# Cross-attention kernel: reordering of the score matmuls, rotary projections and deferred probability transposes in the last layer's steps

A Trainium2 kernel in raw Bass, reviewed for correctness before it was run.

## The reference

~~~python
import numpy as np
import jax
import jax.numpy as jnp
def _softmax(x, axis=-1):
    return jax.nn.softmax(x, axis=axis)
def _gelu(x):
    return jax.nn.gelu(x, approximate=True)
def _silu(x):
    return jax.nn.silu(x)
def _sigmoid(x):
    return jax.nn.sigmoid(x)
def _layernorm(x, axis=-1, eps=1e-05):
    m = jnp.mean(x, axis=axis, keepdims=True)
    v = jnp.var(x, axis=axis, keepdims=True)
    return (x - m) / jnp.sqrt(v + eps)
def _scatter_add(tgt, idx, src, axis=0):
    return tgt.at[idx].add(src)
def _segment_sum(src, seg, n):
    return jax.ops.segment_sum(src, seg, n)
kernel_name = 'mk_xattn_seq_d2_seqx_r8_88ffeb'
def setup_inputs(seed: int=0):
    np.random.seed(seed)
    _w = jnp.asarray
    def _rec_inputs():
        import jax
        import jax.numpy as jnp
        _rk = jax.random.key(seed)
        x = -0.0002928 + 1 * jax.random.normal(jax.random.fold_in(_rk, 1), (32, 64, 128), jnp.float32)
        _lenS = 64 - jax.random.randint(jax.random.fold_in(_rk, 7), (32,), 0, max(1, 64 // 4) + 1, jnp.int32)
        _lenS2 = 64 - jax.random.randint(jax.random.fold_in(_rk, 8), (32,), 0, max(1, 64 // 4) + 1, jnp.int32)
        _ctx_1024P = jax.random.normal(jax.random.fold_in(_rk, 11), (32, 16, 128), jnp.float32)
        _ctx_1024c = jax.random.dirichlet(jax.random.fold_in(_rk, 511), 0.3 * jnp.ones((16,), jnp.float32), (32, 64))
        _ctx_1024t = jnp.einsum('bsk,bkd->bsd', _ctx_1024c, _ctx_1024P)
        _ctx_1024t = _ctx_1024t * jax.lax.rsqrt(jnp.mean(jnp.square(_ctx_1024t)) + 1e-12) * 0.953939
        ctx_1024 = -1.39393e-06 + 0.999914 * (_ctx_1024t + 0.3 * jax.random.normal(jax.random.fold_in(_rk, 611), (32, 64, 128), jnp.float32))
        _validS = jnp.arange(64)[None, :] < _lenS[:, None]
        _validS2 = jnp.arange(64)[None, :] < _lenS2[:, None]
        _causal = jnp.tril(jnp.ones((64, 64), dtype=bool))
        mask_BxS2_bf1 = jnp.ones((32, 64), dtype=bool)
        return (x, ctx_1024, mask_BxS2_bf1)
    x, ctx_1024, mask_BxS2_bf1 = _rec_inputs()
    def _L0_xattn_setup():
        import jax, jax.numpy as jnp
        import numpy as np
        import math
        E = 128
        H = 16
        DK = 64
        DV = 64
        B = 2
        S = 256
        NEG_INF = float('-inf')
        def _layer_norm(x, gamma, beta, eps=1e-12):
            mean = x.mean(-1, keepdims=True)
            var = ((x - mean) ** 2).mean(-1, keepdims=True)
            return gamma * (x - mean) / jnp.sqrt(var + eps) + beta
        def _mha(q_in, k_in, v_in, wq, bq, wk, bk, wv, bv, wo, bo, padding_mask, causal):
            Bq, Sq, _ = q_in.shape
            Sk = k_in.shape[1]
            q = (q_in @ wq + bq).reshape(Bq, Sq, H, DK).transpose(0, 2, 1, 3)
            k = (k_in @ wk + bk).reshape(Bq, Sk, H, DK).transpose(0, 2, 1, 3)
            v = (v_in @ wv + bv).reshape(Bq, Sk, H, DV).transpose(0, 2, 1, 3)
            scores = jnp.einsum('bhqd,bhkd->bhqk', q, k)
            if causal:
                causal_mask = jnp.triu(jnp.ones((Sq, Sk), dtype=bool), k=1)
                scores = jnp.where(causal_mask[None, None], NEG_INF, scores)
            if padding_mask is not None:
                scores = jnp.where(padding_mask[:, None, None, :], scores, NEG_INF)
            attn = jax.nn.softmax(scores / math.sqrt(DK), axis=-1)
            attn = jnp.nan_to_num(attn, nan=0.0, posinf=0.0, neginf=0.0)
            out = jnp.einsum('bhqk,bhkd->bhqd', attn, v)
            out = out.transpose(0, 2, 1, 3).reshape(Bq, Sq, H * DV)
            return out @ wo + bo
        key = jax.random.key(seed)
        ks = jax.random.split(key, 24)
        s = 0.02
        def w(i, shape):
            return (s * jax.random.normal(ks[i], shape)).astype(jnp.float32)
        inp = {'input': jax.random.normal(ks[0], (B, S, E), dtype=jnp.float32), 'encoder_output': jax.random.normal(ks[1], (B, S, E), dtype=jnp.float32), 'src_mask': jnp.ones((B, S), dtype=bool), 'trg_mask': jnp.ones((B, S), dtype=bool), 'sa_wq': w(2, (E, H * DK)), 'sa_bq': jnp.zeros((H * DK,), jnp.float32), 'sa_wk': w(3, (E, H * DK)), 'sa_bk': jnp.zeros((H * DK,), jnp.float32), 'sa_wv': w(4, (E, H * DV)), 'sa_bv': jnp.zeros((H * DV,), jnp.float32), 'sa_wo': w(5, (H * DV, E)), 'sa_bo': jnp.zeros((E,), jnp.float32), 'ca_wq': w(6, (E, H * DK)), 'ca_bq': jnp.zeros((H * DK,), jnp.float32), 'ca_wk': w(7, (E, H * DK)), 'ca_bk': jnp.zeros((H * DK,), jnp.float32), 'ca_wv': w(8, (E, H * DV)), 'ca_bv': jnp.zeros((H * DV,), jnp.float32), 'ca_wo': w(9, (H * DV, E)), 'ca_bo': jnp.zeros((E,), jnp.float32), 'ffn_w1': w(10, (E, 4 * E)), 'ffn_b1': jnp.zeros((4 * E,), jnp.float32), 'ffn_w2': w(11, (4 * E, E)), 'ffn_b2': jnp.zeros((E,), jnp.float32), 'ln1_g': jnp.ones((E,), jnp.float32), 'ln1_b': jnp.zeros((E,), jnp.float32), 'ln2_g': jnp.ones((E,), jnp.float32), 'ln2_b': jnp.zeros((E,), jnp.float32), 'ln3_g': jnp.ones((E,), jnp.float32), 'ln3_b': jnp.zeros((E,), jnp.float32)}
        return inp
    _L0_xattn_all = _L0_xattn_setup()
    _L0_xattn_in = {k: v for k, v in _L0_xattn_all.items() if k in ('sa_wq', 'sa_bq', 'sa_wk', 'sa_bk', 'sa_wv', 'sa_bv', 'sa_wo', 'sa_bo', 'ca_wq', 'ca_bq', 'ca_wk', 'ca_bk', 'ca_wv', 'ca_bv', 'ca_wo', 'ca_bo', 'ffn_w1', 'ffn_b1', 'ffn_w2', 'ffn_b2', 'ln1_g', 'ln1_b', 'ln2_g', 'ln2_b', 'ln3_g', 'ln3_b')}
    del _L0_xattn_all
    def _L1_xattn_setup():
        import jax, jax.numpy as jnp
        import numpy as np
        NUM_HEADS = 16
        HEAD_DIM = 64
        D_MODEL = 128
        ROPE_BASE = 10000.0
        def rope(x):
            B, S, H, D = x.shape
            inv_freq = 1.0 / ROPE_BASE ** (jnp.arange(0, D, 2, dtype=jnp.float32) / D)
            t = jnp.arange(S, dtype=jnp.float32)
            freqs = jnp.einsum('s,d->sd', t, inv_freq)
            cos = jnp.cos(freqs)[None, :, None, :]
            sin = jnp.sin(freqs)[None, :, None, :]
            x1, x2 = (x[..., 0::2], x[..., 1::2])
            r1 = x1 * cos - x2 * sin
            r2 = x2 * cos + x1 * sin
            out = jnp.stack([r1, r2], axis=-1).reshape(B, S, H, D)
            return out.astype(x.dtype)
        key = jax.random.key(seed)
        ks = jax.random.split(key, 8)
        B, Sq, Skv = (4, 128, 256)
        d = D_MODEL
        hd = NUM_HEADS * HEAD_DIM
        scale = 1.0 / np.sqrt(d)
        return {'decoder_query': jax.random.normal(ks[0], (B, Sq, d), jnp.float32), 'encoder_key_value': jax.random.normal(ks[1], (B, Skv, d), jnp.float32), 'mask': jnp.ones((B, Skv), dtype=bool), 'Wq': jax.random.normal(ks[2], (d, hd), jnp.float32) * scale, 'Wk': jax.random.normal(ks[3], (d, hd), jnp.float32) * scale, 'Wv': jax.random.normal(ks[4], (d, hd), jnp.float32) * scale, 'Wo': jax.random.normal(ks[5], (hd, d), jnp.float32) * (1.0 / np.sqrt(hd)), 'ln_gamma': jnp.ones((d,), jnp.float32), 'ln_beta': jnp.zeros((d,), jnp.float32)}
    _L1_xattn_all = _L1_xattn_setup()
    _L1_xattn_in = {k: v for k, v in _L1_xattn_all.items() if k in ('Wq', 'Wk', 'Wv', 'Wo', 'ln_gamma', 'ln_beta')}
    del _L1_xattn_all
    return {'x': x, 'ctx_1024': ctx_1024, 'mask_BxS2_bf1': mask_BxS2_bf1, 'L0_xattn_sa_wq': _L0_xattn_in['sa_wq'], 'L0_xattn_sa_bq': _L0_xattn_in['sa_bq'], 'L0_xattn_sa_wk': _L0_xattn_in['sa_wk'], 'L0_xattn_sa_bk': _L0_xattn_in['sa_bk'], 'L0_xattn_sa_wv': _L0_xattn_in['sa_wv'], 'L0_xattn_sa_bv': _L0_xattn_in['sa_bv'], 'L0_xattn_sa_wo': _L0_xattn_in['sa_wo'], 'L0_xattn_sa_bo': _L0_xattn_in['sa_bo'], 'L0_xattn_ca_wq': _L0_xattn_in['ca_wq'], 'L0_xattn_ca_bq': _L0_xattn_in['ca_bq'], 'L0_xattn_ca_wk': _L0_xattn_in['ca_wk'], 'L0_xattn_ca_bk': _L0_xattn_in['ca_bk'], 'L0_xattn_ca_wv': _L0_xattn_in['ca_wv'], 'L0_xattn_ca_bv': _L0_xattn_in['ca_bv'], 'L0_xattn_ca_wo': _L0_xattn_in['ca_wo'], 'L0_xattn_ca_bo': _L0_xattn_in['ca_bo'], 'L0_xattn_ffn_w1': _L0_xattn_in['ffn_w1'], 'L0_xattn_ffn_b1': _L0_xattn_in['ffn_b1'], 'L0_xattn_ffn_w2': _L0_xattn_in['ffn_w2'], 'L0_xattn_ffn_b2': _L0_xattn_in['ffn_b2'], 'L0_xattn_ln1_g': _L0_xattn_in['ln1_g'], 'L0_xattn_ln1_b': _L0_xattn_in['ln1_b'], 'L0_xattn_ln2_g': _L0_xattn_in['ln2_g'], 'L0_xattn_ln2_b': _L0_xattn_in['ln2_b'], 'L0_xattn_ln3_g': _L0_xattn_in['ln3_g'], 'L0_xattn_ln3_b': _L0_xattn_in['ln3_b'], 'L1_xattn_Wq': _L1_xattn_in['Wq'], 'L1_xattn_Wk': _L1_xattn_in['Wk'], 'L1_xattn_Wv': _L1_xattn_in['Wv'], 'L1_xattn_Wo': _L1_xattn_in['Wo'], 'L1_xattn_ln_gamma': _L1_xattn_in['ln_gamma'], 'L1_xattn_ln_beta': _L1_xattn_in['ln_beta']}
def reference(x, ctx_1024, mask_BxS2_bf1, L0_xattn_sa_wq, L0_xattn_sa_bq, L0_xattn_sa_wk, L0_xattn_sa_bk, L0_xattn_sa_wv, L0_xattn_sa_bv, L0_xattn_sa_wo, L0_xattn_sa_bo, L0_xattn_ca_wq, L0_xattn_ca_bq, L0_xattn_ca_wk, L0_xattn_ca_bk, L0_xattn_ca_wv, L0_xattn_ca_bv, L0_xattn_ca_wo, L0_xattn_ca_bo, L0_xattn_ffn_w1, L0_xattn_ffn_b1, L0_xattn_ffn_w2, L0_xattn_ffn_b2, L0_xattn_ln1_g, L0_xattn_ln1_b, L0_xattn_ln2_g, L0_xattn_ln2_b, L0_xattn_ln3_g, L0_xattn_ln3_b, L1_xattn_Wq, L1_xattn_Wk, L1_xattn_Wv, L1_xattn_Wo, L1_xattn_ln_gamma, L1_xattn_ln_beta):
    import jax
    import jax.numpy as jnp
    def _L0_xattn_ref(input, encoder_output, src_mask, trg_mask, sa_wq, sa_bq, sa_wk, sa_bk, sa_wv, sa_bv, sa_wo, sa_bo, ca_wq, ca_bq, ca_wk, ca_bk, ca_wv, ca_bv, ca_wo, ca_bo, ffn_w1, ffn_b1, ffn_w2, ffn_b2, ln1_g, ln1_b, ln2_g, ln2_b, ln3_g, ln3_b):
        import jax, jax.numpy as jnp
        import numpy as np
        import math
        E = 128
        H = 16
        DK = 64
        DV = 64
        B = 2
        S = 256
        NEG_INF = float('-inf')
        def _layer_norm(x, gamma, beta, eps=1e-12):
            mean = x.mean(-1, keepdims=True)
            var = ((x - mean) ** 2).mean(-1, keepdims=True)
            return gamma * (x - mean) / jnp.sqrt(var + eps) + beta
        def _mha(q_in, k_in, v_in, wq, bq, wk, bk, wv, bv, wo, bo, padding_mask, causal):
            Bq, Sq, _ = q_in.shape
            Sk = k_in.shape[1]
            q = (q_in @ wq + bq).reshape(Bq, Sq, H, DK).transpose(0, 2, 1, 3)
            k = (k_in @ wk + bk).reshape(Bq, Sk, H, DK).transpose(0, 2, 1, 3)
            v = (v_in @ wv + bv).reshape(Bq, Sk, H, DV).transpose(0, 2, 1, 3)
            scores = jnp.einsum('bhqd,bhkd->bhqk', q, k)
            if causal:
                causal_mask = jnp.triu(jnp.ones((Sq, Sk), dtype=bool), k=1)
                scores = jnp.where(causal_mask[None, None], NEG_INF, scores)
            if padding_mask is not None:
                scores = jnp.where(padding_mask[:, None, None, :], scores, NEG_INF)
            attn = jax.nn.softmax(scores / math.sqrt(DK), axis=-1)
            attn = jnp.nan_to_num(attn, nan=0.0, posinf=0.0, neginf=0.0)
            out = jnp.einsum('bhqk,bhkd->bhqd', attn, v)
            out = out.transpose(0, 2, 1, 3).reshape(Bq, Sq, H * DV)
            return out @ wo + bo
        residual = input
        sa = _mha(input, input, input, sa_wq, sa_bq, sa_wk, sa_bk, sa_wv, sa_bv, sa_wo, sa_bo, trg_mask, causal=True)
        x = _layer_norm(sa + residual, ln1_g, ln1_b)
        residual = x
        ca = _mha(x, encoder_output, encoder_output, ca_wq, ca_bq, ca_wk, ca_bk, ca_wv, ca_bv, ca_wo, ca_bo, src_mask, causal=False)
        x = _layer_norm(ca + residual, ln2_g, ln2_b)
        residual = x
        h = jax.nn.relu(x @ ffn_w1 + ffn_b1)
        x = _layer_norm(h @ ffn_w2 + ffn_b2 + residual, ln3_g, ln3_b)
        return x
    def _L1_xattn_ref(decoder_query, encoder_key_value, mask, Wq, Wk, Wv, Wo, ln_gamma, ln_beta):
        import jax, jax.numpy as jnp
        import numpy as np
        NUM_HEADS = 16
        HEAD_DIM = 64
        D_MODEL = 128
        ROPE_BASE = 10000.0
        def rope(x):
            B, S, H, D = x.shape
            inv_freq = 1.0 / ROPE_BASE ** (jnp.arange(0, D, 2, dtype=jnp.float32) / D)
            t = jnp.arange(S, dtype=jnp.float32)
            freqs = jnp.einsum('s,d->sd', t, inv_freq)
            cos = jnp.cos(freqs)[None, :, None, :]
            sin = jnp.sin(freqs)[None, :, None, :]
            x1, x2 = (x[..., 0::2], x[..., 1::2])
            r1 = x1 * cos - x2 * sin
            r2 = x2 * cos + x1 * sin
            out = jnp.stack([r1, r2], axis=-1).reshape(B, S, H, D)
            return out.astype(x.dtype)
        B, Sq, d = decoder_query.shape
        Skv = encoder_key_value.shape[1]
        H, Dh = (NUM_HEADS, HEAD_DIM)
        q = (decoder_query @ Wq).reshape(B, Sq, H, Dh)
        k = (encoder_key_value @ Wk).reshape(B, Skv, H, Dh)
        v = (encoder_key_value @ Wv).reshape(B, Skv, H, Dh)
        q = rope(q)
        k = rope(k)
        q = q.transpose(0, 2, 1, 3) * (1.0 / jnp.sqrt(jnp.asarray(Dh, q.dtype)))
        k = k.transpose(0, 2, 1, 3)
        v = v.transpose(0, 2, 1, 3)
        scores = jnp.einsum('bhqd,bhkd->bhqk', q, k)
        m = mask[:, None, None, :]
        scores = jnp.where(m, scores, jnp.asarray(-1000000000.0, scores.dtype))
        attn = jax.nn.softmax(scores, axis=-1)
        out = jnp.einsum('bhqk,bhkd->bqhd', attn, v).reshape(B, Sq, H * Dh)
        out = out @ Wo
        x = decoder_query + out
        mu = jnp.mean(x, axis=-1, keepdims=True)
        var = jnp.var(x, axis=-1, keepdims=True)
        y = (x - mu) * jax.lax.rsqrt(var + 0.001) * ln_gamma + ln_beta
        return y
    x = _L0_xattn_ref(x, ctx_1024, mask_BxS2_bf1, mask_BxS2_bf1, L0_xattn_sa_wq, L0_xattn_sa_bq, L0_xattn_sa_wk, L0_xattn_sa_bk, L0_xattn_sa_wv, L0_xattn_sa_bv, L0_xattn_sa_wo, L0_xattn_sa_bo, L0_xattn_ca_wq, L0_xattn_ca_bq, L0_xattn_ca_wk, L0_xattn_ca_bk, L0_xattn_ca_wv, L0_xattn_ca_bv, L0_xattn_ca_wo, L0_xattn_ca_bo, L0_xattn_ffn_w1, L0_xattn_ffn_b1, L0_xattn_ffn_w2, L0_xattn_ffn_b2, L0_xattn_ln1_g, L0_xattn_ln1_b, L0_xattn_ln2_g, L0_xattn_ln2_b, L0_xattn_ln3_g, L0_xattn_ln3_b)
    x = _L1_xattn_ref(x, ctx_1024, mask_BxS2_bf1, L1_xattn_Wq, L1_xattn_Wk, L1_xattn_Wv, L1_xattn_Wo, L1_xattn_ln_gamma, L1_xattn_ln_beta)
    return x
_drawn_inputs = setup_inputs
def setup_inputs(seed=0):
    import zlib
    import numpy as np
    out = dict(_drawn_inputs(seed))
    spreads = {'L0_xattn_sa_bq': (0.0, 0.8),
     'L0_xattn_sa_bk': (0.0, 0.8),
     'L0_xattn_sa_bv': (0.0, 0.1),
     'L0_xattn_sa_bo': (0.0, 0.1),
     'L0_xattn_ca_bq': (0.0, 0.8),
     'L0_xattn_ca_bk': (0.0, 0.8),
     'L0_xattn_ca_bv': (0.0, 0.1),
     'L0_xattn_ca_bo': (0.0, 0.1),
     'L0_xattn_ffn_b1': (0.0, 0.27),
     'L0_xattn_ffn_b2': (0.0, 0.1),
     'L0_xattn_ln1_g': (1.0, 0.2),
     'L0_xattn_ln1_b': (0.0, 0.1),
     'L0_xattn_ln2_g': (1.0, 0.2),
     'L0_xattn_ln2_b': (0.0, 0.1),
     'L0_xattn_ln3_g': (1.0, 0.2),
     'L0_xattn_ln3_b': (0.0, 0.1),
     'L1_xattn_ln_gamma': (1.0, 0.2),
     'L1_xattn_ln_beta': (0.0, 0.1)}
    factors = {'L0_xattn_sa_wq': 8.0, 'L0_xattn_sa_wk': 8.0, 'L0_xattn_ca_wq': 8.0, 'L0_xattn_ca_wk': 8.0}
    for name, (base, spread) in spreads.items():
        noise = np.random.default_rng([zlib.crc32(name.encode()), seed]).standard_normal(out[name].shape)
        drawn = base * np.exp(spread * noise) if base else spread * noise
        out[name] = jnp.asarray(drawn.astype(out[name].dtype))
    for name, factor in factors.items():
        out[name] = (out[name] * factor).astype(out[name].dtype)
    return out
~~~

## The kernel before

This version passed the check below.

Parts that the change does not touch are left out, as marked.

~~~python
from contextlib import ExitStack
import numpy as np
import concourse.bass as bass
from concourse import mybir
ALU = mybir.AluOpType
ACT = mybir.ActivationFunctionType
F32 = mybir.dt.float32
F32R = mybir.dt.float32r
BF16 = mybir.dt.bfloat16
AX_X = mybir.AxisListType.X
B, S, E = 32, 64, 128
H, D = 16, 64
PAIRS = H // 2
UNITS = B // 2
CU = 2
CT = CU * 128
LAYERS = 3
N = LAYERS * UNITS
FFN = 512
FC = FFN // 128
HALF = PAIRS // 2
NEG = -1.0e30
BANKS = 4
FIRST, END = -2, N + 2
def projected(u):
    g = u // 2 + 1
    return g if g < N // 2 else None
def ffn_chunk(u):
    g = (u - 5) // 2
    return g if u % 2 and UNITS // 2 <= g < UNITS else None
def attends(u):
    return 0 <= u < N
def turns(u):
    return 0 <= u - 1 < N
def finishes(u):
    return 0 <= u - 2 < N
def rotary(u):
    return projected(u) is not None and projected(u) * 2 // UNITS == 2
def split_heads(u):
    return 2 * UNITS <= u < N
def heads_in_ring(u):
    return finishes(u) and u >= 2 * UNITS
def turned_in(u):
    return projected(u + 1) if u % 2 else projected(u)
def turn_in_step(g):
    return 2 * g - 3 if by_head(2 * g - 2) else 2 * g - 2
def split_in(u):
    g = projected(u + 1)
    return g if u % 2 and g is not None and g * CU < 2 * UNITS else None
def by_head(u):
    return attends(u) and rotary(u)
def defers(u):
    return by_head(u) and u > 2 * UNITS - 1
def turned_by(u):
    return "AA" if by_head(u) or u >= N - 2 else "DD"
def rest_by_scalar(u):
    return by_head(u) and by_head(u + 1)
def gain_step(f):
    return f + 1 if f >= 2 * UNITS - 3 else f
def gained(u):
    return next((f for f in (u - 1, u) if ffn_chunk(f) is not None and gain_step(f) == u), None)
def fills(u):
    heads = [("O", b, "D" if u >= N and b else "A") for b in range(2)] if heads_in_ring(u) else []
    turn_in = [("T", 0, "AD")] if u % 2 == 0 and UNITS <= 2 * (u // 2 + 1) and projected(u) is not None and not by_head(u) else []
    values = [("V", j, "A") for j in range(2)] if attends(u) else []
    probabilities = [("P", j, turned_by(u)[j]) for j in range(2)] if turns(u) and not defers(u) else []
    deferred = [("PP", j, "A") for j in range(2)] if defers(u - 1) else []
    result = [("Y", 0, "D")] if finishes(u) else []
    project = []
    if projected(u) is not None:
        name = "K" if u % 2 else "Q"
        for j in range(4):
            project.append((name + "r", j, "D") if rotary(u) else (name, j, ("AAAD" if u == FIRST else "ADAD" if u < 0 else "AAAA")[j]))
    next_in = [("T", 0, "AD")] if u % 2 and by_head(u + 1) else []
    if by_head(u):
        ffn = [("FT", 0, "AD")], [("F1", 0, "A"), ("F1", 1, "A")], [("F2", 0, "D")]
        into, inside, outof = ffn if ffn_chunk(u) is not None else ([], [], [])
        return deferred + into + project[:2] + heads + project[2:] + values + inside + result + outof + probabilities + next_in
    if ffn_chunk(u) is not None:
        return [("FT", 0, "AD")] + values + probabilities + [("F1", 0, "A"), ("F1", 1, "A")] + project + [("F2", 0, "D")] \
            + result + next_in
    if u == N - 2:
        return deferred + values + heads + probabilities + result
    if u % 2:
        return heads + values + probabilities + project + result
    return deferred + heads + turn_in + values + probabilities + project[:3] + result + project[3:]
class Tally:
    def __init__(self, events):
        self.events = {u: [tuple(e) for e in events(u)] for u in range(FIRST, END)}
    def before(self, u):
        return sum(len(self.events[v]) for v in range(FIRST, u))
    def at(self, u, *event):
        return self.before(u) + self.events[u].index(event) + 1
FILL = Tally(lambda u: [(n, j) for n, j, _ in fills(u)])
EMPTY_A = Tally(lambda u: [(n, j) for n, j, who in fills(u) if "A" in who])
EMPTY_D = Tally(lambda u: [(n, j) for n, j, who in fills(u) if "D" in who])
ALL_FILLS = [(u, n, j, who) for u in range(FIRST, END) for n, j, who in fills(u)]
SCORED = Tally(lambda u: [()] if attends(u) else [])
SHIFTED = Tally(lambda u: [(0,), (1,)] if attends(u) and not by_head(u) else [])
EXPED = Tally(lambda u: [(0,), (1,)] if attends(u) else [])
NORMED = Tally(lambda u: ([(0,)] if rest_by_scalar(u) else [(0,), (1,)]) if attends(u) else [])
NORMED_REST = Tally(lambda u: [()] if rest_by_scalar(u) else [])
WEIGHTED = Tally(lambda u: [()] if finishes(u) and not heads_in_ring(u) else [])
HEADED = Tally(lambda u: [(0,), (1,)] if finishes(u) and not heads_in_ring(u) else [])
def by_vector(u):
    return u == END - 1
def vector_steps(u):
    steps = []
    for name, at, *of in vector_order(u):
        if name == "max":
            steps += [("max", at)] + ([("eighth",)] if by_head(u) and not split_heads(u) and at else [])
        elif name == "sum":
            steps += [("sum",), ("recip",)] + ([] if split_heads(u) else [("rinv",)])
        elif name == "fstat":
            steps += [("fstat", 0), ("fstat", 1), ("fmv", 0), ("fmv", 1)]
        elif name in ("fgain", "fout"):
            steps += [(name, 0), (name, 1)]
        elif name == "empty" and fills(of[0] if of else u)[at][0] == "Y":
            y = of[0] if of else u
            steps += [("stat", y), ("mv", y)] + ([("gain",), ("out",)] if by_vector(u) else [])
    return steps
LN_STEPS = ["eps", "rstd", "mr", "scaled", "norm", "gain"]
def residual_steps(u):
    return [("rbias",), ("rbo",), ("res",)] if finishes(u) and u - 2 < 2 * UNITS else []
PSTEP = Tally(lambda u: residual_steps(u)
              + ([("fres",)] if ffn_chunk(u) is not None else [])
              + ([(n, 0) for n in (LN_STEPS[:2] if by_vector(u) else LN_STEPS + ["out"])] if finishes(u) else [])
              + ([("feps",), ("frstd",)] if ffn_chunk(u) is not None else []))
def rotations(name, j):
    return (0, 1) if (name, j) == ("Kr", 3) else (1,)
ROTATED = Tally(lambda u: [(n, j, v) for n, j, _ in fills(u) if n[1:] == "r" for v in rotations(n, j)])
def stat_step(u):
    return N - 1 if u == N - 2 else u
def vector_order(u):
    emptied = [("empty", at) for at, (_, _, who) in enumerate(fills(u)) if "D" in who]
    if not attends(u):
        weights = [("weights", 0), ("weights", 1)]
        return weights + emptied if u == FIRST else emptied + weights[1:] if u < 0 else emptied
    before = [("norm", j, u - 1) for j in range(1 if rest_by_scalar(u - 1) else 2)] if by_head(u - 1) else []
    maxima = [("max", 0)] + ([] if split_heads(u) else [("max", 1)])
    fgain = [("fgain", 0)] if gained(u) is not None else []
    fout = [("fout", 0)] if ffn_chunk(u - 2) is not None else []
    names = [fills(u)[at][0] for _, at in emptied]
    def those(*wanted):
        return [e for e, n in zip(emptied, names) if n in wanted]
    weights, more_weights = [("weights", 0)], [("weights", 1)]
    ffn = those("F2")
    stat = [("fstat", 0)] if ffn else []
    if by_head(u):
        late, fout = (fout, []) if ffn else ([], fout)
        return fout + fgain + maxima + those("FT") + those("Qr", "Kr") + before + [("sum", 0)] + more_weights + late + those("Y") \
# ... lines 152 to 154 left out
    if u == N - 1:
        late = [("empty", len(fills(N - 2)) - 1, N - 2)]
        return maxima + [("shift", 0), ("shift", 1)] + late + [("norm", 0, u - 1), ("norm", 1, u - 1), ("sum", 0),
                                                               ("norm", 0, u), ("norm", 1, u)] + those("Y")
    head = maxima + before + those("FT") + ([] if u % 2 else those("T")) + [("shift", 0), ("shift", 1)] + those("P")
    if by_head(u + 1):
        return head + [("sum", 0), ("norm", 0, u)] + weights + [("norm", 1, u)] + fout + more_weights + ffn + those("Y", "T") + stat
    if u % 2:
        return head + [("sum", 0), ("norm", 0, u), ("norm", 1, u)] + weights + fout + ffn + stat + fgain + those("Y")
    return head + [("sum", 0), ("norm", 0, u), ("norm", 1, u)] + weights + those("Y")
VSTEP = Tally(vector_steps)
def scalar_order(u):
    emptied = [(at, n, j) for at, (n, j, who) in enumerate(fills(u)) if "A" in who]
    first = ("PP",) if attends(u) and u >= N - 2 else ("PP", "O", "FT", "V")
    ahead = [e for e in emptied if e[1] in first or e[1] == "T" and u % 2 == 0]
    return ahead, [e for e in emptied if e not in ahead]
def build(nc, a, out):
    ctx = ExitStack()
    with ctx:
        def sb(name, shape, dt=F32):
            return ctx.enter_context(nc.sbuf_tensor(name, shape, dt))
        def psum(name):
            return ctx.enter_context(nc.psum_tensor(name, [128, 512], F32))
        def sem(name):
            return ctx.enter_context(nc.semaphore(name))
        X = sb("X", [128, UNITS, E])
# ... lines 181 to 236 left out
        ps_a = ctx.enter_context(nc.psum_tensor("ps_a", [128, 4, 512], F32))
# ... lines 238 to 279 left out
        N_CONST = 2
        EYES, CAUSAL, W1_SPLIT = 4, 7, 9
        MULTIPLIED = 4
        READY = 4
        FIRST_MASKED, FIRST_VALID, MASKED, FOLD = 2, 5, 7, 23
        VALID = {4: (0, slice(4, 10), 10), 5: (0, slice(10, 16), 13), 6: (1, slice(0, 8), 16), 7: (1, slice(8, 16), 19)}
# ... lines 286 to 311 left out
        def _(sp):
            tokens = a["x"].rearrange("(u b) s e -> (b s) u e", b=2)
            turned_x, context = (a[n].rearrange("e (g u t) -> e g u t", u=CU, t=2 * S) for n in ("x_turned", "ctx_turned"))
            first, second = slice(0, H * D // 2), slice(H * D // 2, H * D)
            sp.dma_start(raw[:, 0, :, :], turned_x[:, 0, :, :]).then_inc(raw_loaded[0], 16)
            sp.dma_start(w_raw[0][:, first], weight(0, "q")[:, first]).then_inc(half_loaded, 16)
            sp.dma_start(w_raw[0][:, second], weight(0, "q")[:, second]).then_inc(w_loaded[0], 16)
            sp.dma_start(w_raw[1][:, :], weight(0, "k")).then_inc(w_loaded[1], 16)
            sp.dma_start(columns[:, :], a["columns"]).then_inc(first_loaded, 16)
            sp.dma_start(mask_u8[:, :, :, :], a["mask_BxS2_bf1"].rearrange("(u b) k -> u b k", b=2).partition_broadcast(128))\
              .then_inc(mask_loaded, 16)
            sp.dma_start(w_raw[2][:, :], weight(0, "v")).then_inc(w_loaded[2], 16)
            sp.dma_start(raw[:, 1, :, :], turned_x[:, 1, :, :]).then_inc(raw_loaded[1], 16)
            for layer in range(2):
                sp.dma_start(wo[:, layer, :, :], weight(layer, "o").rearrange("(p r) e -> r p e", r=128))\
                  .then_inc(wo_loaded, 16)
            sp.dma_start(raw[:, 2:UNITS // CU, :, :], turned_x[:, 2:UNITS // CU, :, :]).then_inc(raw_loaded[2], 16)
            sp.dma_start(across[:, :, :], rows(a["across"])).then_inc(const_loaded, 16)
            sp.dma_start(X[:, :, :], tokens).then_inc(x_loaded, 16)
            sp.dma_start(rope[:, :, :, :], a["rope"]).then_inc(const_loaded, 16)
            sp.dma_start(w1_raw, a["L0_xattn_ffn_w1"]).then_inc(w1_loaded, 16)
            sp.dma_start(w2[:, :, :], a["L0_xattn_ffn_w2"].rearrange("(c r) e -> r c e", r=128)).then_inc(w2_loaded, 16)
            result = out.rearrange("(u b) s e -> (b s) u e", b=2)
            for u in range(1, END + 1):
                if u in (1, UNITS + 1):
                    layer = u // UNITS
                    for n in range(3):
                        sp.wait_ge(w_ready[n], parts_ready(layer, n))
                        sp.dma_start(w_raw[n][:, :], weight(layer + 1, "qkv"[n])).then_inc(w_loaded[n], 16)
                if u == UNITS + 3:
                    sp.wait_ge(filled, FILL.at(UNITS + 1, "Y", 0))
                    sp.dma_start(wo[:, 0, :, :], weight(2, "o").rearrange("(p r) e -> r p e", r=128)).then_inc(wo_loaded, 16)
                if split_in(u) is not None and split_in(u) < UNITS // CU:
                    g = split_in(u)
                    if u == 1:
                        sp.wait_ge(first_split, 2)
                    sp.wait_ge(inputs_split, 2 * g)
                    of = slice(0 if u == 1 else g, g + 1)
                    sp.dma_start(raw[:, of, :, :], context[:, of, :, :]).then_inc(context_loaded, 16)
                done = u - 3
                if 2 * UNITS <= done < N:
                    if by_vector(u - 1):
                        sp.wait_ge(dve_step, VSTEP.at(u - 1, "out"))
                    else:
                        sp.wait_ge(pool_step, PSTEP.at(u - 1, "out", 0))
                    v = done % 2
                    sp.dma_start(result[:, done % UNITS:done % UNITS + 1, :], y_out[:, v:v + 1, :]).then_inc(stored[v], 16)
            for v in range(2):
                sp.wait_ge(stored[v], 16 * UNITS // 2)
        @block.tensor
        def _(pe):
            mm = nc.tensor.matmul
            def split_product(dst, w, x):
                mm(dst, w[0], x[0], start=True, stop=False)
                mm(dst, w[0], x[1], start=False, stop=False)
                return mm(dst, w[1], x[0], start=False, stop=True)
            def scores(u):
                par, v, layer = u // 2 % 2, u % 2, u // UNITS
                if by_head(u - 1):
                    pe.wait_ge(exped, EXPED.before(u))
                elif SHIFTED.before(u):
                    pe.wait_ge(shifted, SHIFTED.before(u))
                if layer == 2:
                    pe.wait_ge(rotated, ROTATED.at(u - 1 - v, "Kr", 3, v))
                elif v == 0:
                    out_of_bank(u - 1, "K", 2)
                    out_of_bank(u - 1, "K", 3)
                if layer == 2:
                    if u == 2 * UNITS:
                        pe.wait_ge(setup_dve, FOLD)
                        pe.wait_ge(headed, HEADED.before(u))
                    for i in range(4):
                        for b in range(2):
                            of = slice(32 * i, 32 * i + 32)
                            m = mask[of, 1, u % UNITS, b:b + 1, :]
                            mm(ps_a[64 * b:64 * b + 64, i ^ b, 0:256], fold[of, :], m.broadcast_to([32, 4, S]),
                               start=True, stop=False, skip_group_check=True)
                    score_quads(u, range(2))
                    if not defers(u - 1):
                        score_quads(u, range(2, 4))
                    return
                for h in range(2):
                    for b in range(2):
                        of = slice(64 * h, 64 * h + 64)
                        m = mask[of, 0 if layer == 0 else 1, u % UNITS, b:b + 1, :]
                        mm(ps_a[64 * b:64 * b + 64, h ^ b, :], eye_bf[of, of], m.broadcast_to([64, 8, S]),
                           start=True, stop=False, skip_group_check=True)
                for p in range(PAIRS):
                    for h in range(2):
                        for b in range(2):
                            t = (2 * v + b) * S
                            of = slice(64 * h, 64 * h + 64)
                            last = mm(ps_a[64 * b:64 * b + 64, h ^ b, 64 * p:64 * p + 64],
                                      qT[of, par, p, t:t + S], kT[of, par, p, t:t + S],
                                      start=False, stop=True, skip_group_check=True)
                last.then_inc(scored, 1)
            def score_quads(u, quads):
                par, v = u // 2 % 2, u % 2
                for quad in quads:
                    for half in range(2):
                        for i in range(4):
                            for b in range(2):
                                t = (2 * v + b) * S
                                of = slice(32 * i, 32 * i + 32)
                                last = mm(ps_a[64 * b:64 * b + 64, i ^ b, 64 * quad:64 * quad + 64],
                                          qT[of, par, 2 * quad + half, t:t + S], kT[of, par, 2 * quad + half, t:t + S],
                                          start=False, stop=half == 1, skip_group_check=True)
                if quad == H // 4 - 1:
                    last.then_inc(scored, 1)
            def weight_values(u):
                w, last = u - 2, None
                for j in range(2):
                    if defers(u - 1):
                        out_of_bank(u, "PP", j)
                    else:
                        out_of_bank(u - 1, "P", j)
                if heads_in_ring(u):
                    for b in range(2):
                        bank_free(u, head_at(u) + b)
                for p in range(PAIRS):
                    for g in range(2):
                        for b in range(2):
                            c = g ^ b
                            of = slice(64 * g, 64 * g + 64)
                            q = 128 * (p % HALF) + 64 * b
                            before, last = last, mm(head_bank(u, b)[64 * c:64 * c + 64, 64 * p:64 * p + 64],
                                      vv[of, w % 2, c, p, :], probsT[of, p // HALF, q:q + 64],
                                      start=True, stop=True, skip_group_check=True)
                if heads_in_ring(u):
                    before.then_inc(filled, 1)
                    last.then_inc(filled, 1)
                else:
                    last.then_inc(weighted, 1)
            def out_of_bank(u, name, j):
                who = {(n, k): w for n, k, w in fills(u)}[name, j]
                if "A" in who:
                    pe.wait_ge(act_emptied, EMPTY_A.at(u, name, j))
                if "D" in who:
                    pe.wait_ge(dve_emptied, EMPTY_D.at(u, name, j))
            def bank_free(u, at):
                n = FILL.before(u) + at
                if n >= BANKS:
                    was_u, was_name, was_j, who = ALL_FILLS[n - BANKS]
                    if "A" in who:
                        pe.wait_ge(act_emptied, EMPTY_A.at(was_u, was_name, was_j))
                    if "D" in who:
                        pe.wait_ge(dve_emptied, EMPTY_D.at(was_u, was_name, was_j))
            def fill(u, at, name, j):
                bank = ring(u, at)
                bank_free(u, at)
                if name == "T":
                    g = turned_in(u)
                    layer, first = g * CU // UNITS, g * CU % UNITS
                    if layer == 1:
                        pe.wait_ge(pool_step, PSTEP.at(g * CU + 1 - UNITS + 2, "out", 0))
                    else:
                        pe.wait_ge(dve_step, VSTEP.at(g * CU + 7 - UNITS, "fout", 1))
                    for k in range(CU):
                        last = nc.tensor.transpose(bank[:, 128 * k:128 * k + 128], X[:, first + k, :], eye[:, :])
                elif name == "V":
                    if j == 0 and u % UNITS == 0:
# ... lines 473 to 480 left out
                    last = mm(bank[:, :], x[1], w[0], start=False, stop=True)
                elif name in ("P", "PP"):
                    unit = u - len(name)
                    if rest_by_scalar(unit) and j == 1:
                        pe.wait_ge(normed_rest, NORMED_REST.at(unit))
# ... lines 486 to 503 left out
                    if j == 0:
                        if g * CU % UNITS == 0:
                            pe.wait_ge(w_ready[n_w], parts_ready(g * CU // UNITS, n_w) - (1 if name == "Q" and g == 0 else 0))
                    if (name, j, g) == ("Q", 2, 0):
                        pe.wait_ge(w_ready[0], 2)
                    for k in range(2):
                        of = slice(256 * j + k, 256 * j + 256, 2) if name[1:] == "r" else slice(128 * (2 * j + k), 128 * (2 * j + k) + 128)
                        last = split_product(by_unit(bank[:, CT * k:CT * k + CT]),
                                             [s[:, of] for s in (w_hi[n_w], w_lo[n_w])], x)
                elif name == "Y":
                    if heads_in_ring(u):
                        for b in range(2):
                            out_of_bank(u, "O", b)
                    else:
                        pe.wait_ge(headed, HEADED.at(u, 1))
                    layer = (u - 2) // UNITS
                    if u - 2 in (0, 2 * UNITS):
                        pe.wait_ge(wo_loaded, 32 if layer < 2 else 48)
                    for p in range(PAIRS):
                        last = mm(bank[:, 0:E], headsT[:, p, :, :].rearrange("r b q -> r (b q)"), wo[:, layer % 2, p, :],
                                  start=(p == 0), stop=(p == PAIRS - 1))
                elif name == "FT":
                    pe.wait_ge(pool_step, PSTEP.at(u - 2, "out", 0))
                    for v in range(2):
                        k = (u - 5 + v) % 4
                        last = nc.tensor.transpose(bank[:, 128 * v:128 * v + 128], x2[:, k, :], eye[:, :])
                elif name == "F1":
                    if j == 0:
                        pe.wait_ge(setup_pool, W1_SPLIT)
                        pe.wait_ge(act_emptied, EMPTY_A.at(u, "FT", 0))
                        pe.wait_ge(dve_emptied, EMPTY_D.at(u, "FT", 0))
                    for k in range(2):
                        c = 2 * j + k
                        last = split_product(bank[:, CT * k:CT * k + CT],
                                             [s[:, 128 * c:128 * c + 128] for s in (w1_hi, w1_lo)],
                                             (x2T_hi[:, :], x2T_lo[:, :]))
                else:
                    pe.wait_ge(act_emptied, EMPTY_A.at(u, "F1", 1))
                    pe.wait_ge(w2_loaded, 16)
                    for v in range(2):
                        for c in range(FC):
                            last = mm(bank[:, E * v:E * v + E], hT[:, c, 128 * v:128 * v + 128], w2[:, c, :],
                                      start=(c == 0), stop=(c == FC - 1))
                last.then_inc(filled, 1)
            def bias_of_values():
                for layer in range(2):
                    pe.wait_ge(multiplied, MULTIPLIED * (layer + 1))
                    mm(ps_a[:, 2 + layer, 0:E], valid[:, 2, 0:1].broadcast_to([128, 128]), products(layer)[:, 0, :],
                       start=True, stop=True).then_inc(bvwo_done, 1)
            def keep_clock(n):
                for _ in range(n):
                    mm(ps_a[:, 0, 0:128], eye[:, :], eye[:, :], start=True, stop=True)
            pe.wait_ge(setup_pool, EYES)
            keep_clock(8)
            for u in range(FIRST, END):
                if u in (0, READY):
                    pe.wait_ge(setup_dve, MASKED if u else FIRST_MASKED)
                if attends(u) and u != N - 1:
                    scores(u)
                if u == 2:
                    pe.wait_ge(bvwo_read, 2)
                if finishes(u) and not heads_in_ring(u):
                    weight_values(u)
                for at, (name, j, _) in enumerate(fills(u)):
                    if (u, name, j) == (N - 2, "P", 0):
                        scores(N - 1)
                    if (name, j) == ("O", 0):
                        weight_values(u)
                    elif name != "O":
                        fill(u, at, name, j)
                    if (name, j) == ("PP", 1) and attends(u):
                        score_quads(u, range(2, 4))
                if u == 1:
                    bias_of_values()
        @block.scalar
        def _(act):
            def empty(u, at, name, j):
                bank = ring(u, at)
                act.wait_ge(filled, FILL.before(u) + at + 1)
                if name == "O":
                    ins = nc.scalar.activation(headsT[:, :, j, :], bank[:, :].rearrange("r (p q) -> r p q", q=S), ACT.Copy)
                elif name == "T":
                    g = turned_in(u)
                    ins = nc.scalar.activation(inputs_of(g)[0][0][:, :, 0:2 * S], by_unit(bank[:, 0:CT]), ACT.Copy)
                elif name == "FT":
                    ins = nc.scalar.activation(x2T_hi[:, :], bank[:, 0:CT], ACT.Copy)
                elif name == "V":
                    if u == N - 2:
                        act.wait_ge(filled, FILL.at(u, "O", 1))
                    ins = nc.scalar.activation(vv[:, u % 2, j, :, :].rearrange("k p d -> k (p d)"), bank[:, :], ACT.Copy)
                elif name in ("P", "PP"):
                    ins = nc.scalar.activation(probsT[:, j, :], bank[:, :], ACT.Copy)
                elif name in ("Q", "K"):
                    g = projected(u)
                    to, bias = (qT, bq) if name == "Q" else (kT, bk)
                    for k in range(2):
                        p = 2 * j + k
                        ins = nc.scalar.activation(to[:, g % 2, p, :], bank[:, CT * k:CT * k + CT], ACT.Identity,
                                                   bias=bias[:, g * CU // UNITS, p:p + 1])
                elif name == "F1":
                    for k in range(2):
                        c = 2 * j + k
                        ins = nc.scalar.activation(hT[:, c, :], bank[:, CT * k:CT * k + CT], ACT.Relu,
                                                   bias=b1[:, c:c + 1])
                ins.then_inc(act_emptied, 1)
            def heads_out(u):
                act.wait_ge(weighted, WEIGHTED.at(u))
                for b in range(2):
                    nc.scalar.activation(headsT[:, :, b, :], head_bank(u, b).rearrange("r (p q) -> r p q", q=S), ACT.Copy)\
                      .then_inc(headed, 1)
            def exponentials(u, j):
                if j == 0 and defers(u - 1):
                    act.wait_ge(filled, FILL.at(u, "PP", 1))
                if by_head(u):
                    act.wait_ge(dve_step, VSTEP.at(u, "max", 0) if split_heads(u) else VSTEP.at(u, "eighth"))
                    for n in range(8 * j, 8 * j + 8):
                        if split_heads(u):
                            scale, bank, k = 1.0, n % 4, n // 4
                            at = 4 * bank + k
                        else:
                            scale, bank, k = float(D) ** -0.5, n % 2, n // 2
                            at = PAIRS * bank + k
                        ins = nc.scalar.activation(probs[:, u % 2, n, :], ps_a[:, bank, 64 * k:64 * k + 64], ACT.Exp,
                                                   bias=top[:, at:at + 1], scale=scale)
                    ins.then_inc(exped, 1)
                    return
                act.wait_ge(shifted, SHIFTED.at(u, j))
                if split_heads(u):
                    p = probs[:, u % 2, :, :].rearrange("q (f m) k -> q m f k", m=4)[:, 2 * j:2 * j + 2, :, :]
                    nc.scalar.activation(p, p, ACT.Exp).then_inc(exped, 1)
                    return
                p = probs[:, u % 2, j::2, :]
                nc.scalar.activation(p, p, ACT.Exp, scale=float(D) ** -0.5).then_inc(exped, 1)
            def normalise_rest(u):
                act.wait_ge(dve_step, VSTEP.at(u, "recip" if split_heads(u) else "rinv"))
                factor = inv if split_heads(u) else rinv
                for n in range(8, 16):
                    ins = nc.scalar.activation(probs[:, u % 2, n, :], probs[:, u % 2, n, :], ACT.Copy,
                                               scale=factor[:, u % 2, n:n + 1])
                ins.then_inc(normed_rest, 1)
            def split_high(u, after_input=False):
# ... lines 645 to 655 left out
                if layer:
                    if not after_input:
                        act.wait_ge(filled, FILL.before(u))
                    else:
# ... lines 660 to 662 left out
            for u in range(FIRST, END):
                if u != FIRST:
                    split_high(u)
                if u == 2:
                    act.wait_ge(const_loaded, 16 * N_CONST)
                if by_head(u):
                    if finishes(u) and not heads_in_ring(u):
                        heads_out(u)
                    waiting = list(range(2))
                    for at, (name, j, who) in enumerate(fills(u)):
                        if "A" not in who:
                            continue
                        while waiting and ((name, j) == ("V", 0) or (name, j) == ("O", 0) and len(waiting) == 2):
                            exponentials(u, waiting.pop(0))
                        empty(u, at, name, j)
                        if (name, j) == (("F1", 1) if ffn_chunk(u) is not None else ("V", 1)):
                            split_high(u, after_input=True)
                            if by_head(u - 1):
                                normalise_rest(u - 1)
                    continue
# ... lines 683 to 689 left out
                for at, name, j in ahead:
                    empty(u, at, name, j)
                if attends(u):
                    for j in range(2):
                        exponentials(u, j)
                if finishes(u) and not heads_in_ring(u):
                    heads_out(u)
                for at, name, j in behind:
# ... lines 698 to 705 left out
        def _(dve):
            V = nc.vector
            def empty(u, at):
# ... lines 709 to 743 left out
                elif name == "F2":
                    if ffn_chunk(u - 2) is not None:
                        dve.wait_ge(dve_step, VSTEP.at(u, "fout", 1))
                    dve.wait_ge(pool_step, PSTEP.at(u, "fres"))
# ... lines 748 to 796 left out
            def maximum(u, j):
                dve.wait_ge(scored, SCORED.at(u))
                if split_heads(u):
                    V.tensor_reduce(top[:, :].rearrange("q (m f) -> q m f", m=4),
                                    ps_a[:, :, 0:256].rearrange("q m (f k) -> q m f k", k=S), AX_X, ALU.max,
                                    negate=by_head(u)).then_inc(dve_step, 1)
                else:
                    V.tensor_reduce(top[:, PAIRS * j:PAIRS * j + PAIRS], score_heads(u, j), AX_X, ALU.max)\
                     .then_inc(dve_step, 1)
                    if by_head(u) and j == 1:
                        dve.wait_ge(dve_step, VSTEP.at(u, "max", 1))
                        V.tensor_scalar(top[:, :], top[:, :], -float(D) ** -0.5, None, ALU.mult).then_inc(dve_step, 1)
            def shift(u, j):
                if j == 0 and defers(u - 1):
                    dve.wait_ge(filled, FILL.at(u, "PP", 1))
                if j == 0 and u == N - 1:
                    dve.wait_ge(filled, FILL.at(u - 1, "P", 1))
# ... lines 814 to 923 left out
        def _(pool):
            G = nc.gpsimd
# ... lines 926 to 951 left out
            def rotate(u, groups):
                for j in groups:
# ... lines 954 to 956 left out
                    for v in parts:
                        of = slice(128 * v, 128 * v + 128) if len(parts) == 2 else slice(0, CT)
                        G.tensor_tensor(to[:, projected(u) % 2, 2 * j:2 * j + 2, of], *[t[:, :, of] for t in turned(j)],
                                        ALU.add).then_inc(rotated, 1)
# ... lines 961 to 1004 left out
            def step(u):
# ... lines 1006 to 1011 left out
                if u == FIRST:
                    pool.wait_ge(first_split, 2)
                    repeat(0)
                if split_in(u) is not None:
                    split_inputs(u)
                if ffn_chunk(u) is not None:
                    k = (u - 5) % 4
                    G.tensor_tensor(fres[:, :, :], x2[:, k:k + 2, :], b2[:, None, :].broadcast_to([128, 2, E]),
# ... lines 1020 to 1022 left out
                if finishes(u):
# ... lines 1024 to 1029 left out
                    layer_norm(u, z[:, v, :], mv[:, v, :], dst, [0, 1, 3][layer], [0, 0, 1][layer])
                if ffn_chunk(u) is not None:
                    pool.wait_ge(dve_step, VSTEP.at(u, "fmv", 1))
                    G.tensor_tensor(frstd[:, :], fmv[:, :, 1], epsilon[:, 0:1].broadcast_to([128, 2]), ALU.add)\
# ... lines 1034 to 1067 left out
_INS = ['x', 'ctx_1024', 'mask_BxS2_bf1',
# ... lines 1069 to 1074 left out
def rotary_tables():
    inv_freq = (1.0 / 10000.0 ** (np.arange(0, D, 2, dtype=np.float32) / np.float32(D))).astype(np.float32)
    angle = np.arange(S, dtype=np.float32)[None, :] * np.tile(inv_freq, 4)[:, None]
# ... lines 1078 to 1080 left out
def kernel(**inputs):
# ... lines 1082 to 1096 left out
    aps = {name: nc.dram_tensor("in_" + name, v.shape, mybir.dt.from_np(v.dtype), kind="ExternalInput").ap()
           for name, v in arrays.items()}
    out = nc.dram_tensor("out_0", (B, S, E), F32, kind="ExternalOutput").ap()
# ... lines 1100 to 1103 left out
~~~

## The change

In the last layer's by-head steps the second half of a unit's scores used to wait behind the deferred probability transposes. The change issues the first rotary projection group straight after the first score quads, then the remaining quads, and only then the deferred transposes. The maximum can then start without waiting for the earlier unit's normalised probabilities. Unit N-2, which has no projection, issues all of its quads at once.

~~~diff
--- before.py
+++ after.py
@@ -48,8 +48,10 @@
     g = projected(u + 1)
     return g if u % 2 and g is not None and g * CU < 2 * UNITS else None
 def by_head(u):
     return attends(u) and rotary(u)
+def scores_apart(u):
+    return by_head(u) and u > 2 * UNITS
 def defers(u):
     return by_head(u) and u > 2 * UNITS - 1
 def turned_by(u):
     return "AA" if by_head(u) or u >= N - 2 else "DD"
@@ -74,9 +76,11 @@
     next_in = [("T", 0, "AD")] if u % 2 and by_head(u + 1) else []
     if by_head(u):
         ffn = [("FT", 0, "AD")], [("F1", 0, "A"), ("F1", 1, "A")], [("F2", 0, "D")]
         into, inside, outof = ffn if ffn_chunk(u) is not None else ([], [], [])
-        return deferred + into + project[:2] + heads + project[2:] + values + inside + result + outof + probabilities + next_in
+        first, project = (project[:1], project[1:]) if scores_apart(u) else ([], project)
+        k = 2 - len(first)
+        return first + deferred + into + project[:k] + heads + project[k:] + values + inside + result + outof + probabilities + next_in
     if ffn_chunk(u) is not None:
         return [("FT", 0, "AD")] + values + probabilities + [("F1", 0, "A"), ("F1", 1, "A")] + project + [("F2", 0, "D")] \
             + result + next_in
     if u == N - 2:
@@ -386,9 +390,9 @@
                             m = mask[of, 1, u % UNITS, b:b + 1, :]
                             mm(ps_a[64 * b:64 * b + 64, i ^ b, 0:256], fold[of, :], m.broadcast_to([32, 4, S]),
                                start=True, stop=False, skip_group_check=True)
                     score_quads(u, range(2))
-                    if not defers(u - 1):
+                    if not scores_apart(u):
                         score_quads(u, range(2, 4))
                     return
                 for h in range(2):
                     for b in range(2):
@@ -570,9 +574,9 @@
                     if (name, j) == ("O", 0):
                         weight_values(u)
                     elif name != "O":
                         fill(u, at, name, j)
-                    if (name, j) == ("PP", 1) and attends(u):
+                    if name[1:] == "r" and j == 0 and scores_apart(u):
                         score_quads(u, range(2, 4))
                 if u == 1:
                     bias_of_values()
         @block.scalar
~~~

## The check

The check is the build for the chip, then a run in the instruction-level simulator with its race detector on. The run must end, and the outputs must be finite and agree with the reference within bounds. The ways it can end:

A. it passes
B. a data race: two accesses to the same memory (SBUF, PSUM or DRAM) that nothing orders, a PSUM bank conflict among them
C. a semaphore race: a wait that different increments can meet, or an increment or clear that is not ordered with a wait and can change what the wait sees
D. deadlock or hang: instructions wait on each other for ever, whether the build finds the cycle, the simulator stops, or the run times out
E. NaN or inf turns up in an output or on the way
F. wrong values: finite, but they differ from the reference by more than the check allows
G. a read of memory that was never written or still holds another tile's data, or an access out of bounds
H. the build refuses the kernel: no space, an operand or instruction that the hardware rules do not allow, or a check of the builder such as low-precision accumulation
I. the chip stops the program with an error

## The review, before the run

**Ranges.** `by_head` holds for u = 30..45, `defers` for 32..45, and the new `scores_apart` for 33..45. `ffn_chunk` holds for odd u from 21 to 35, so steps 33 and 35 are both `scores_apart` and FFN steps.

**Score quads.** Exactly one site issues quads 2 and 3 in each step. For u = 33..45 it follows `Qr`/`Kr` group 0. For u = 32, 46 and 47 it is inside `scores`. `scored` therefore still rises once per unit. The test `name[1:] == "r"` matches only `Qr` and `Kr`.

**ps_a.** The mask matmuls at u wait for `EXPED.before(u)` when `by_head(u - 1)`, which includes u = 46. The maximum waits for `SCORED.at(u)`. Safe.

**probs reuse.** `exponentials` and `shift` still wait for `FILL.at(u, "PP", 1)` when `defers(u - 1)`. Earlier scores cannot let step u overwrite the probabilities that PP is still reading. Safe.

**Fill indices.** `O` 0 stays at index 4 in a plain step and 5 in an FFN step. `k = 2 - len(first)` keeps two projection groups ahead of the heads.

**Deadlock.** `Kr` 0 at u = 33 reuses the bank of `Qr` 3 of u = 32, which is emptied in Vector's step 32. PP 0, PP 1 and FT reuse V 0, V 1 and Y of u = 32. None of these needs step 33 to advance. `O` 0 at u = 34 now waits for `Qr` 0 of u = 34, whose emptying needs only the maximum, already scored by then. No cycle found.

**Ring banks and `dve_emptied`: least trust.** `EMPTY_D` numbers the Vector empties in the order of `fills(u)`. Those numbers hold only if Vector empties in that same order. `vector_order` for a by-head step returns `fout + fgain + maxima + those("FT") + those("Qr", "Kr") + ...`, so FT comes before every projection group.

The old fills had `deferred + into + project[:2]`, that is FT, Kr0, Kr1, which agreed. The new fills at u = 33 are:

- 0 Kr0, 1 PP0, 2 PP1, 3 FT, 4 Kr1
- 5 O0, 6 O1, 7 Kr2, 8 Kr3
- 9 V0, 10 V1, 11 F1.0, 12 F1.1, 13 Y, 14 F2, 15 T

With E = `EMPTY_D.before(33)`, the tally now says Kr0 = E+1 and FT = E+2. Vector actually raises the semaphore to E+1 on FT and to E+2 on Kr0. `vector_order` was not changed to follow.

With `BANKS = 4`, Kr1 at index 4 takes the bank of Kr0 at index 0. `bank_free` finds (33, "Kr", 0, "D") and waits for `dve_emptied` ≥ E+1. FT's emptying meets that. TensorE then starts Kr1's `start=True` matmuls in the bank from which Vector is only about to read Kr0. No visible wait in Kr1's fill covers this: the weight waits shown are under `if j == 0` or name Q group 2 of g = 0.

So a TensorE write and a Vector read share one bank with no order between them. The Trainium skill's page "PSUM — Partial Sum Buffer" calls for semaphores by bank and quadrant, since the hardware does not arbitrate. Step 35 has the same list and the same fault.

TensorE's other waits survive the swap. Kr2 reuses FT's bank and waits for E+2, which is merely late. Kr3 waits for Kr1 at E+3, where both orders agree again. Non-FFN steps have no FT, so their orders agree.

**Class of failure.** Vector increments `dve_emptied` in its own program order, so the semaphore itself is not contested. The count simply stands for the wrong bank. Kr0's rotary products could also come out wrong, but the race detector should speak first.

**Unseen lines.** The part of `fill` before the projection's `j == 0` test is left out, as is the Vector body of `empty`. A per-group wait there could hide the hazard, but nothing shown suggests one.

**Numerics, shapes and dtypes.** The same matmuls run on the same operands, so there is nothing new here.

Chances: A 7%, B 83%, C 2%, D 3%, E 1%, F 2%, G 1%, H 1%, I 0%.

Forecast: B

## The result

The version failed with a data race.

~~~text
PsumBankConflict: PSUM bank conflict (core 0): PE WRITE(ps_p3) and the earlier DVE READ(ps_p3) both use PSUM bank 7, partitions 0-31, and nothing orders them: the earlier instruction is DVE instruction #561 and engine PE is only synchronized with DVE instructions through #560. Two engines may not access one 2048-byte PSUM bank within the same 32-partition quadrant at the same time, reads included and whether or not their bytes overlap (here partitions 0-127 on DVE and 0-127 on PE): the bank is one single-ported RAM per partition and the hardware does not arbitrate. On trn2 the NEFF runs to completion and NRT reports TRAINIUM_NC_ERROR_TYPE_PSUM_COLLISION (NRT_EXEC_COMPLETED_WITH_ERR, code 1004), a colliding read can return corrupted data and a colliding Activation or DVE write is mostly dropped; measured for every pairing of a PE write, an Activation read or write and a DVE read or write in one block, clean across quadrants and across banks. Order the two with a semaphore wait, or put them on different banks. (neuron-cc's scheduler fences such pairs, in a pass concourse does not run; Tile serializes the accesses to each PSUM bank.)
Prior Instruction I-10141 : DVE TensorTensor wait:S[filled]>=336 out=[dt.float32@turn_set:[[2048, 128], [1, 1024]]] in=[dt.float32@ps_p3_set:[[512, 128], [0, 2], [1, 512]], dt.float32@rope_set+256:[[512, 128], [64, 4], [0, 4], [1, 64]]] op=AluOpType.mult  update:S[dve_emptied]++1
Current Instruction I-4886 :  PE Matmult wait:S[dve_emptied]>=127 out=[dt.float32@ps_p3_set:[[512, 128], [1, 256]]] in=[dt.float32r@cT_hi_set+384:[[3072, 128], [192, 2], [1, 128]], dt.float32r@wk_hi_set+256:[[1024, 128], [2, 128]]] start_tensor_calc=True stop_tensor_calc=False tile_size=(128, 128) tile_position=(0, 0) 
~~~

## The repair

A later version passed the same check. Against the failing version:

~~~diff
--- before.py
+++ after.py
@@ -73,19 +73,19 @@
         name = "K" if u % 2 else "Q"
         for j in range(4):
             project.append((name + "r", j, "D") if rotary(u) else (name, j, ("AAAD" if u == FIRST else "ADAD" if u < 0 else "AAAA")[j]))
     next_in = [("T", 0, "AD")] if u % 2 and by_head(u + 1) else []
     if by_head(u):
         ffn = [("FT", 0, "AD")], [("F1", 0, "A"), ("F1", 1, "A")], [("F2", 0, "D")]
         into, inside, outof = ffn if ffn_chunk(u) is not None else ([], [], [])
         first, project = (project[:1], project[1:]) if scores_apart(u) else ([], project)
         k = 2 - len(first)
-        return first + deferred + into + project[:k] + heads + project[k:] + values + inside + result + outof + probabilities + next_in
+        return into + first + deferred + project[:k] + heads + project[k:] + values + inside + result + outof + probabilities + next_in
     if ffn_chunk(u) is not None:
         return [("FT", 0, "AD")] + values + probabilities + [("F1", 0, "A"), ("F1", 1, "A")] + project + [("F2", 0, "D")] \
             + result + next_in
     if u == N - 2:
         return deferred + values + heads + probabilities + result
     if u % 2:
         return heads + values + probabilities + project + result
     return deferred + heads + turn_in + values + probabilities + project[:3] + result + project[3:]
 class Tally:
~~~

## Why

**The fault.** `EMPTY_D` numbers Vector's increments of `dve_emptied` in the order of `fills(u)`. Vector raises the semaphore in the order of `vector_order(u)`. The change altered the first order and not the second.

For by-head steps `vector_order` still returns `fout + fgain + maxima + those("FT") + those("Qr", "Kr") + ...`, so FT is emptied before any projection group. The new line `return first + deferred + into + project[:k] + heads + ...` puts the first projection group before FT. The two disagree in a step that has both `scores_apart` and an FFN chunk, which means u = 33 and u = 35.

**Counts.** Summing the lengths of `fills`:

- Steps -2 to 1 hold 4 + 4 + 6 + 8 = 22 fills, and steps 2 to 13 hold 12 × 9 = 108.
- Steps 14 to 29 hold 173, which gives `FILL.before(30)` = 303.
- Steps 30, 31 and 32 hold 9, 14 and 9, so `FILL.before(33)` = 335.

Counting only fills with "D" in the same way gives `EMPTY_D.before(33)` = 126.

At u = 33 the fills begin Kr0, PP0, PP1, FT, Kr1. Kr0 is fill 335, and 335 mod 4 = 3 fits `ps_p3`. Its emptying waits for `filled` ≥ 336, which is the wait in the message. The tally gives Kr0 the value 127 and FT the value 128.

**Order of events.** TensorE fills Kr0, PP0, PP1 and FT, then comes to Kr1, which takes Kr0's bank. `bank_free` finds Kr0 with "D" and waits for `dve_emptied` ≥ 127.

Vector empties FT first and raises the semaphore to 127. Its next emptying is the `TensorTensor` on Kr0. TensorE is released by the 127 that FT raised and starts the matmul on `wk_hi_set+256`, whose offset 256 and step 2 are `slice(256*j + k, ...)` with j = 1 and k = 0. So the matmul is Kr1. The tool reports TensorE synchronised through Vector instruction #560 only, while the read of Kr0 is #561.

**The repair.** The `return` line of the by-head branch in `fills` is the only line changed. It now starts with `into + first + deferred`. At u = 33 the list begins FT, Kr0, PP0, PP1, Kr1.

- FT is 127 and Kr0 is 128 in the tally, which is the order in which Vector raises them.
- Kr1 now reuses FT's bank and waits for FT's two emptyings, `act_emptied` and `dve_emptied` ≥ 127.
- O0, at index 5, reuses Kr0's bank and waits for 128, which Kr0's own read raises.

Both banks are then freed by the emptying that each wait means, so this is a cure and not a way round the detector. In steps without an FFN chunk `into` is empty and the list does not change.

`scores_apart`, the split into `first` and `project`, and the new sites of `score_quads` are kept in the passing version. They are not the cause by themselves; placing `first` ahead of `into` is. The price is that in steps 33 and 35 the first projection group and the later quads stand behind FT.

**Not settled.** The run stopped at its first conflict, so step 35 is shown faulty by reading only. Whether the values would also have come out wrong is not shown. Changing `vector_order` in steps 33 and 35 so that it empties the first projection group before FT would also make the two orders agree; not run.

## On a chip

Yes, it can do harm. By the Trainium skill's page "PSUM — Partial Sum Buffer", a TensorE write overlapping a VectorE read of one bank and quadrant is not arbitrated: the run ends with status 1004 and the read mostly returns wrong data. By the code, Kr1's matmuls can also overwrite Kr0 products that Vector is still to read.

## The review in hindsight

The forecast was right, and so was the place. The deciding step was to set the new fill list beside the `vector_order` line: "the tally now says Kr0 = E+1 and FT = E+2. Vector actually raises the semaphore to E+1 on FT and to E+2 on Kr0." It then followed Kr1 into Kr0's bank through `bank_free`. Counted out, E is 126, and the tool shows the same wait, `dve_emptied` ≥ 127.

It was also right that Kr2's wait was only late, and that steps without FT were unaffected.

One small flaw lies away from the fault. On `O` 0 at u = 34 it says that emptying `Qr` 0 "needs only the maximum". `vector_order` puts `fgain` before the maxima, and `gained(34)` is 33, so that emptying comes after the FFN gain in Vector's order as well. The deadlock argument left this out; the fault does not turn on it.

## What to carry to other kernels

A counted semaphore tells a waiter how many events have happened, not which ones. Where the wait values are computed from one list and the increments come from another engine's program order, a change to either list needs the two compared in every kind of step, especially those where an optional entry appears. Here only the steps with both an FFN transpose and an early projection group disagreed. In a ring of PSUM banks, follow each refill back to the emptying that its wait value really stands for.
